# A change to a kernel

A Trainium2 kernel in raw Bass. Each change is traced through the code before it is run; then its result is given, and at the end why.

## The inputs

From the reference program:

~~~python
kernel_name = 'mk_conv_attn_hybrid_d4_conv_nchw128_r4_25f6aa'
~~~

The reference program's inputs, by name, type and shape:

~~~text
x: float32 [16, 32, 16, 16]
L0_conv_w_theta: float32 [4, 32]
L0_conv_w_phi: float32 [4, 32]
L0_conv_w_g: float32 [16, 32]
L0_conv_w_o: float32 [32, 16]
L0_conv_gamma: float32 [1]
L1_conv_gamma: float32 [32]
L1_conv_beta: float32 [32]
L1_conv_W_in: float32 [128, 32]
L1_conv_conv_w: float32 [64, 1, 4]
L1_conv_conv_b: float32 [64]
L1_conv_W_x: float32 [34, 64]
L1_conv_W_dt: float32 [64, 2]
L1_conv_b_dt: float32 [64]
L1_conv_A_log: float32 [64, 16]
L1_conv_D_skip: float32 [64]
L1_conv_W_out: float32 [32, 64]
L1_conv_W_p: float32 [32, 32]
L1_conv_b_p: float32 [32]
L1_conv_s1: float32 [1]
L1_conv_s2: float32 [1]
L2_attn_Wq: float32 [256, 32]
L2_attn_Wk: float32 [256, 32]
L2_attn_Wv: float32 [256, 32]
L2_attn_Wu: float32 [32, 256]
L2_attn_bu: float32 [32]
L2_ffn_router_w: float32 [32, 8]
L2_ffn_router_b: float32 [8]
L2_ffn_expert_w: float32 [8, 32, 32]
L2_ffn_expert_b: float32 [8, 32]
L3_attn_edge_index: int32 [2, 1048576]
L3_attn_edge_values: float32 [1048576]
L3_attn_positions: float32 [65536, 3]
L3_attn_qkv_w: float32 [32, 96]
L3_attn_qkv_b: float32 [96]
L3_attn_proj_w: float32 [32, 32]
L3_attn_proj_b: float32 [32]
L3_attn_gate_w: float32 [4, 1]
L3_attn_gate_b: float32 [4]
L3_ffn_ffn_w1: float32 [33, 19, 32, 128]
L3_ffn_ffn_b1: float32 [33, 19, 128]
L3_ffn_ffn_w2: float32 [33, 19, 128, 32]
L3_ffn_ffn_b2: float32 [33, 19, 32]
L3_ffn_wq: float32 [33, 19, 32, 32]
L3_ffn_wk: float32 [33, 19, 32, 32]
L3_ffn_wv: float32 [33, 19, 32, 32]
L3_ffn_wo: float32 [33, 19, 32, 32]
L3_ffn_attn_mask: bool [33, 19]
L3_ffn_ffn_mask: bool [33, 19]
~~~

## The kernel

This version passes the check below. Parts that the changes do not touch are left out, as marked.

~~~python
from contextlib import ExitStack
from itertools import islice
import concourse.bass as bass
from concourse import mybir
ALU = mybir.AluOpType
ACT = mybir.ActivationFunctionType
F32 = mybir.dt.float32
BF16 = mybir.dt.bfloat16
I32 = mybir.dt.int32
U32 = mybir.dt.uint32
U8 = mybir.dt.uint8
AX_X = mybir.AxisListType.X
AX_XY = mybir.AxisListType.XY
P = 128
C = 32
G = P // C
J = 4
N = 256
NT = J * N
HALF = 512
B = G * J
def broadcast_rows(ap, rows):
    return bass.AP(ap.tensor, ap.offset, [[0, rows]] + [list(x) for x in ap.ap])
def hybrid_kernel(nc, a, out):
    with ExitStack() as ctx:
        def sb(name, shape, dt=F32):
            return ctx.enter_context(nc.sbuf_tensor(name, shape, dt))
        def sem(name):
            return ctx.enter_context(nc.semaphore(name))
        ps = ctx.enter_context(nc.psum_tensor("ps", [P, 8, HALF], F32))
        def bank(k, n=1):
            return ps[:, k:k + n, :].rearrange("p a b -> p (a b)")
# ... lines 33 to 41 left out
        X = sb("X", [P, NT])
        xn = sb("xn", [P, NT])
        sq = sb("sq", [P, NT])
        rstd = sb("rstd", [P, NT])
# ... lines 46 to 66 left out
        S = 16
        PARTS = 3
        BC = PARTS * 2 * S
        w_rows = sb("w_rows", [P, 2, 2, S])
        pick_state = sb("pick_state", [BC, S, 2, 64], BF16)
        skip_diag = sb("skip_diag", [P, P])
        late = sb("late", [P, 32 * P])
        parts = late[0:BC, 0:J * HALF].bitcast(BF16)
        wout_nat = sb("wout_nat", [P, C])
        wout_t = sb("wout_t", [P, C])
        wout_m = sb("wout_m", [P, 1])
        work = sb("work", [P, 23 * NT])
        def area(at, n):
            return work[:, at * NT:(at + n) * NT]
        theta = area(0, 1)
        pool_w = area(1, 1)
        phi_bd = area(2, 1).rearrange("p (j g m) -> p j g m", j=J, g=G)
        gp_bd = area(3, 1).rearrange("p (j g m) -> p j g m", j=J, g=G)
        small = pool_w[:, 0:2 * N].rearrange("p (k j m) -> p k j m", k=2, j=J)
        pixels = lambda t, h: t[:, h * NT:(h + 1) * NT]
        att = area(4, 2)
        att_t = area(6, 2)
        vb = area(8, 1)
        mx0 = sb("mx0", [P, 32])
        sm0 = sb("sm0", [P, 32])
        rs0 = sb("rs0", [P, 32])
        TAPS = 4
        taps_in = area(21, 1)[:, 0:64 * TAPS].rearrange("p (d k) -> p d k", k=TAPS)
        w_taps = area(21, 1)[:, 256:256 + 2 * TAPS * 64].rearrange("p (v k d) -> p v k d", v=2, k=TAPS)
        skip_1 = area(21, 1)[:, 768:768 + P]
        skip_2 = area(21, 1)[:, 896:896 + P]
        u_act = area(5, 4)
        z_act = area(9, 4)
        dt_act = area(13, 4)
        dtu = area(17, 4)
        c_part = [area(1 + k, 1).bitcast(BF16)[:, 0:NT] for k in range(PARTS)]
        minus = sb("minus", [P, P], BF16)
        x1 = sb("x1", [P, J, N + TAPS - 1])
        x2 = sb("x2", [P, J, N + TAPS - 1])
        dA = sb("dA", [P, 2, NT])
        dBu = sb("dBu", [P, 2, NT])
        hst = sb("hst", [P, 2, NT])
# ... lines 109 to 117 stand in the diff
        bn6 = sb("bn6", [P, J, 6])
        bn2 = sb("bn2", [P, J, 2])
        rs4 = sb("rs4", [P, J])
        H2 = 8
        WT = N // C
        wq2 = sb("wq2", [C, H2, C])
        wk2 = sb("wk2", [C, H2, C])
        wv2 = sb("wv2", [C, H2, C])
        wu_nat = sb("wu_nat", [C, H2 * C])
        wu_t = sb("wu_t", [C, H2 * C])
        w_km = sb("w_km", [P, H2, P])
        w_vu = sb("w_vu", [P, H2 * C])
        b_u = sb("b_u", [P, 1])
        band = sb("band", [P, 3, C])
        older, upto, after = band[:, 0, :], band[:, 1, :], band[:, 2, :]
        idle_bf = sb("idle_bf", [P, HALF], BF16)
        zero_bf = sb("zero_bf", [P, P], BF16)
        qm = area(0, 8).rearrange("p (t h q) -> p t h q", h=H2, q=C)
        s2_buf = [area(8 + k, 1) for k in range(3)]
        pt_buf = [area(11 + k, 1) for k in range(2)]
        lu_buf = [area(13 + 2 * k, 2).rearrange("p (g m w q) -> p g m w q", g=G, m=WT, w=2) for k in range(2)]
        vm_buf = [area(19 + k, 1) for k in range(4)]
        PAD = C + N
        xpad = work[:, 17 * NT:17 * NT + J * PAD].rearrange("p (j t) -> p j t", t=PAD)
        UNITS = 2 * J
        SEGS = G * WT
        mx2 = sb("mx2", [P, 2, SEGS])
        sm2 = sb("sm2", [P, 2, SEGS])
        E2 = 8
        r_bd = sb("r_bd", [P, G, E2])
        e_bd = x1[:, :, :].rearrange("p j t -> p (j t)")[:, 0:NT].rearrange("p (e g c) -> p e g c", g=G, c=C)
        rb_all = sb("rb_all", [P, G, E2])
        THIRD = 3 * G * E2
        eb_bd = x2[THIRD:P, 0, 0:P]
        gate_t = area(13, 1)[THIRD:P, :]
        gate_parts = area(13, 1)[0:THIRD, 0:HALF].bitcast(BF16)
        pick_expert = area(18, 1)[0:THIRD, N:N + HALF].bitcast(BF16).rearrange("p (e g c) -> p e g c", e=E2, c=C)
        split = area(17, 1)[:, 0:3 * N // 2].bitcast(BF16).rearrange("p (t k e) -> p t k e", k=3, e=G * E2)
        rank = sb("rank", [P, E2])
        TT = 2 * J
# ... lines 158 to 180 left out
        cand_i = hC[:, 0, 0:SEG].bitcast(U32)
        cand = hC[:, 1, 0:SEG]
        k_a = hC[:, 1, SEG:2 * SEG].bitcast(I32)
        k_b = hC[:, 1, 2 * SEG:3 * SEG].bitcast(I32)
        k_key = hC[:, 1, 3 * SEG:4 * SEG].bitcast(I32)
# ... lines 186 to 202 left out
        col_hot = hC[:, 0, 0:SLOTS * C // 2].bitcast(BF16).rearrange("p (s c) -> p s c", c=C)
# ... lines 204 to 210 left out
        g_x = hC[:, 0, SLOTS * C // 2:SLOTS * C // 2 + GW].bitcast(I32)
        g_u = hC[:, 0, SLOTS * C // 2 + GW:SLOTS * C // 2 + 2 * GW]
# ... lines 213 to 244 left out
        vm3 = [flat2(hst), flat2(hC)]
        SC = G * BL * KN
        k3 = work[:, 6 * NT:6 * NT + J * BL * KN].rearrange("p (s k) -> p s k", k=KN)
        s3 = [work[:, 6 * NT + (j + 1) * SC:6 * NT + (j + 2) * SC] for j in range(J)]
# ... lines 249 to 320 left out
        gathered = sem("gathered")
# ... lines 322 to 388 left out
        act_chain = sem("act_chain")
        bd0_ready = sem("bd0_ready")
        first_ps = sem("first_ps")
        FIRST_PS = dict(theta=1, phi=2, g=3, logits=4, values=6, turned=7, out=9)
        first_sb = sem("first_sb")
        FIRST_SB = dict(theta=1, phi=2, g=3, values=4, exp=5, turned=7)
        pooled = sem("pooled")
        POOLED = dict(phi=1, phi_half=2, g=3)
        shifted0 = sem("shifted0")
        prob0 = sem("prob0")
        norm_in = sem("norm_in")
        centred = sem("centred")
        squared = sem("squared")
        variance = sem("variance")
        rstd_sb = sem("rstd_sb")
        bn_sb = sem("bn_sb")
        rs4_sb = sem("rs4_sb")
        normed = sem("normed")
        w1_dve = sem("w1_dve")
        win_sb = sem("win_sb")
        wdt_ps = sem("wdt_ps")
        x1_sb = sem("x1_sb")
        x12 = sem("x12")
        x2_sb = sem("x2_sb")
        taps_sb = sem("taps_sb")
        xz_ps = sem("xz_ps")
        uz_sb = sem("uz_sb")
        UZ = dict(u=1, z=3)
        dt_ps = sem("dt_ps")
        dt_parts = sem("dt_parts")
        dt_log = sem("dt_log")
        dt_sb = sem("dt_sb")
        dt_later = sem("dt_later")
        dtu_sb = sem("dtu_sb")
        w_rows_sb = sem("w_rows_sb")
        b_rows_ps = sem("b_rows_ps")
        b_rows_sb = sem("b_rows_sb")
        b_out = sem("b_out")
        b_in = [sem(f"b_in{k}") for k in range(4)]
        part_ps = sem("part_ps")
# ... lines 429 to 434 stand in the diff
        dbu_done = sem("dbu_done")
        scan_done = sem("scan_done")
        hc_done = sem("hc_done")
        gated = sem("gated")
        wp_ps = sem("wp_ps")
        x_new = sem("x_new")
        stored = sem("stored")
        block = ctx.enter_context(nc.Block())
        def load_w0(names):
            for g in range(G):
                r = slice(C * g, C * g + C)
                for k, name, rows in names:
                    yield nat0[C * g:C * g + rows, k, r], a["L0_conv_w_" + name]
        QUERY_KEY, VALUE = ((0, "theta", 4), (1, "phi", 4)), ((2, "g", 16),)
        def load_wo():
            for g in range(G):
                r = slice(C * g, C * g + C)
                yield nat0[r, 3, r], a["L1_conv_W_p"]
                yield wo_nat[r, C * g:C * g + 16], a["L0_conv_w_o"]
            yield gamma0[:, :], broadcast_rows(a["L0_conv_gamma"], P)
        def load_w1():
            over = lambda n, v: bass.AP(v.tensor, v.offset, [[0, n]] + [list(x) for x in v.ap])
            split = lambda n, t: t
            col = lambda v: v.rearrange("(c o) -> c o", o=1)
            for dst, name in ((ln_g, "gamma"), (ln_b, "beta"), (b_p[:, :], "b_p")):
                yield split(G, dst), over(G, col(a["L1_conv_" + name]))
            for g in range(G):
                r = slice(C * g, C * g + C)
                yield win_nat[r, :, :], a["L1_conv_W_in"].rearrange("(r e) c -> e r c", e=C)
                k = g % 2
                yield wout_nat[r, :], a["L1_conv_W_out"][:, C * k:C * k + C]
            yield taps_in.rearrange("p d k -> p (d k)"), \
                broadcast_rows(a["L1_conv_conv_w"].rearrange("d o k -> (d o k)"), P)
            yield s1[:, :], broadcast_rows(a["L1_conv_s1"], P)
            yield s2[:, :], broadcast_rows(a["L1_conv_s2"], P)
            for dst, name in ((conv_b, "conv_b"), (b_dt, "b_dt"), (d_skip, "D_skip")):
                yield split(2, dst[:, :]), over(2, col(a["L1_conv_" + name]))
            yield split(2, a_log[:, :]), over(2, a["L1_conv_A_log"])
            for v in range(2):
                r = slice(64 * v, 64 * v + 64)
# ... lines 475 to 491 left out
        n_ex = 16 * len(list(load_experts()))
# ... lines 493 to 511 left out
        n_w3 = 16 * len(list(load_w3()))
        n_w2 = 16 * len(list(load_w2()))
        n_w0 = 16 * len(list(load_w0(QUERY_KEY + VALUE)))
        n_wo = 16 * len(list(load_wo()))
        n_w1 = 16 * len(list(load_w1()))
# ... lines 517 to 569 left out
        def _(sp):
# ... lines 571 to 595 left out
            for r in range(PARTS):
                sp.wait_ge(part_round, r + 1)
                for j in range(J):
                    sp.dma_start(parts[2 * S * r:2 * S * (r + 1), j * NT:(j + 1) * NT],
                                 c_part[r][2 * S * j:2 * S * (j + 1), :]).then_inc(c_in, 16)
            sp.wait_ge(b_out, 16)
            late_weights = load_w3()
            for i in range(J * S):
                j, n = i // S, i % S
# ... lines 605 to 608 left out
                for v in range(2):
                    sp.dma_start(b_buf[i % 4][64 * v:64 * v + 64, :],
                                 broadcast_rows(b_dram[j, S * v + n, :], 64)).then_inc(b_in[i % 4], 16)
# ... lines 612 to 655 left out
        def _(pool):
# ... lines 657 to 718 left out
            for k in range(2):
                for v in range(2):
                    nc.gpsimd.tensor_scalar(w_rows[:, k, v, :], wx_t[:, 2 + k * S:2 + (k + 1) * S],
# ... lines 722 to 726 left out
            nc.gpsimd.tensor_copy(pick_state[:, :, :, :],
                                  diag[0:BC, :].rearrange("p (v n) -> p n v", v=2).unsqueeze(3)
                                  .to_broadcast([BC, S, 2, 64])).then_inc(w_rows_sb, 1)
# ... lines 730 to 744 left out
                link(nc.gpsimd.affine_select(out=upto[r, :], in_=upto[r, :], compare_op=ALU.is_ge,
                                             fill=0.0, base=0, pattern=[[1, C]], channel_multiplier=-1))
                link(nc.gpsimd.affine_select(out=after[r, :], in_=after[r, :], compare_op=ALU.is_gt,
                                             fill=0.0, base=0, pattern=[[-1, C]], channel_multiplier=1))
            pool.wait_ge(bd0_ready, 2)
            for t in (w_q3, w_k3, w_p3):
                link(nc.gpsimd.memset(t[:, :], 0.0))
            link(nc.gpsimd.memset(w_v3, 0.0))
            link(nc.gpsimd.memset(head_scale[:, :], float(C // H3) ** -0.5))
            for g in range(G):
                r = slice(C * g, C * g + C)
                link(nc.gpsimd.affine_select(out=head_scale[r, :], in_=head_scale[r, :],
                                             compare_op=ALU.is_ge, fill=0.0, base=0,
                                             pattern=[[-8, H3]], channel_multiplier=1))
                link(nc.gpsimd.affine_select(out=head_scale[r, :], in_=head_scale[r, :],
                                             compare_op=ALU.is_ge, fill=0.0, base=7,
                                             pattern=[[8, H3]], channel_multiplier=-1))
            nc.gpsimd.memset(b_v3[:, :], 0.0).then_inc(filled, 1)
            pool.wait_ge(filled, FILLED["w3"])
            nc.gpsimd.iota(rank[:, :], pattern=[[-1, E2]], base=E2, channel_multiplier=0,
                           allow_small_or_imprecise_dtypes=True).then_inc(filled, 1)
            def gather(i, done=gathered):
                nc.gpsimd.indirect_dma_start(
                    out=hit[:, i // C, 0, i % C:i % C + 1], out_offset=None,
                    in_=a["L3_attn_edge_values"].rearrange("(e o) -> e o", o=1),
                    in_offset=bass.IndirectOffsetOnAxis(ap=tab_i[:, i:i + 1], axis=0)).then_inc(done, 16)
            def state_input(i):
                j, n = i // S, i % S
                if i == 0:
                    pool.wait_ge(dtu_sb, 1)
                    pool.wait_ge(hot_used, 2)
                    pool.wait_ge(rows_sb, SLOTS // CHUNK)
                pool.wait_ge(b_in[i % 4], 32 * (i // 4 + 1))
                if i >= 2:
                    pool.wait_ge(scan_done, i - 1)
                nc.gpsimd.tensor_tensor(dBu[:, i % 2, :], dtu[:, j * NT:(j + 1) * NT], b_buf[i % 4],
                                        ALU.mult).then_inc(dbu_done, 1)
            def later_delta(j, quarter):
                r = slice(j * NT + quarter * N, j * NT + (quarter + 1) * N)
                pool.wait_ge(dt_log, j + 1)
# ... lines 785 to 790 stand in the diff
                if i + 2 < J * S:
                    state_input(i + 2)
                j, n = i // S, i % S
                if i == GATHER_STEPS[0]:
# ... lines 795 to 800 stand in the diff
            nc.gpsimd.memset(xpad[:, :, 0:C], 0.0).then_inc(filled, 1)
            def spaced_gather(i):
                pool.wait_ge(gathered, 16 * i)
                gather(i)
            for i in range(len(GATHER_STEPS), EARLY - 5):
                spaced_gather(i)
            pool.wait_ge(x_new, 2 * 2)
            pool.wait_ge(w_rows_sb, 1)
            pool.wait_ge(filled, FILLED["alone"])
            for v in range(2):
                nc.gpsimd.tensor_copy(pick_expert[:, :, 2 * v:2 * v + 2, :],
                                      pick_state[:, :, v, 0:C].rearrange("p (q e) c -> p e q c", e=E2))
            link(nc.gpsimd.memset(eb_bd, 0.0))
            nc.gpsimd.memset(e_bd, 0.0).then_inc(filled, 1)
            for i in range(EARLY - 5, EARLY):
                spaced_gather(i)
            pool.wait_ge(over_sb, 1)
            more = pool.value_load(over_i[0:1, 0:1], min_val=0, max_val=P)
            with pool.If(more > 0):
                pool.wait_ge(gathered, 16 * EARLY)
                with pool.Fori(0, EDGES // (P * GW)) as t:
                    for k, dst in ((0, g_row), (1, g_col)):
                        src = a["L3_attn_edge_index"][k, :].rearrange("(t p f) -> t p f", p=P, f=GW)
                        nc.gpsimd.dma_start(dst, src[bass.ds(t, 1), :, :].rearrange(
                            "o p f -> (o p) f")).then_inc(gen_in, 16)
                    pool.wait_ge(gen_done, t + 1)
                    pool.sem_inc(loop_passed, 1)
                pool.wait_ge(tab_dve, 2)
                for i in range(2 * C):
                    gather(i, gathered_again)
                pool.wait_ge(gathered_again, 16 * 2 * C)
            pairs = lambda s: s.rearrange("p (s k) -> p s k", k=C)
            def window_weights(u):
                pool.wait_ge(s2_scale, u + 1)
                nc.gpsimd.tensor_tensor(pairs(s2_buf[u % 3]), pairs(s2_buf[u % 3]),
                                        sm2[:, u % 2, :].unsqueeze(2).to_broadcast([P, SEGS, C]),
                                        ALU.mult).then_inc(s2_prob, 1)
            def window_bands(u):
                src = pt_buf[u % 2].rearrange("p (g m q) -> p g m q", g=G, m=WT)
                dst = lu_buf[u % 2]
                pool.wait_ge(p2_t, u + 1)
                if u >= 2:
                    pool.wait_ge(o2_ps, u - 1)
                nc.gpsimd.tensor_tensor(dst[:, :, :, 0, :], src,
                                        upto.unsqueeze(1).unsqueeze(1).to_broadcast([P, G, WT, C]), ALU.mult)
                nc.gpsimd.tensor_tensor(dst[:, :, 0:WT - 1, 1, :], src[:, :, 1:, :],
                                        after.unsqueeze(1).unsqueeze(1).to_broadcast([P, G, WT - 1, C]),
                                        ALU.mult).then_inc(p2_sb, 1)
            units_gathers = iter(range(EARLY, 2 * C))
            for u in range(UNITS):
                window_weights(u)
                if u >= 1:
                    window_bands(u - 1)
# ... lines 854 to 859 stand in the diff
            pool.wait_ge(hit_sb, 1)
            for k in range(2):
                nc.gpsimd.dma_start(bias_dram[k, :].rearrange("(s p c) -> p s c", s=2, c=C),
                                    hit[:, :, k, :]).then_inc(bias_out, 16)
            pool.wait_ge(bias_out, 32)
            for h in range(H3):
                for k, dst in ((0, wgt), (1, msk)):
                    nc.gpsimd.dma_start(dst[C * h:C * h + C, :, 0:C],
                                        bias_dram[k, :].rearrange("(b q c) -> q b c", b=BL, c=C)
                                        ).then_inc(bias_in, 16)
            pool.wait_ge(x_new, 2 * 3)
            nc.gpsimd.iota(code_base, pattern=[[-4 * NOPS, NB], [-4, NOPS]], base=4 * STEPS,
                           channel_multiplier=0, allow_small_or_imprecise_dtypes=True).then_inc(filled, 1)
            def block_weights(j):
                keys = s3[j].rearrange("p (s k) -> p s k", k=KN)
                a_ = a3[j].rearrange("p (s k) -> p s k", k=C)
                pool.wait_ge(s3_sums, j + 1)
                nc.gpsimd.tensor_tensor(a_, keys[:, :, 0:C], mx3[:, j, :].unsqueeze(2)
                                        .to_broadcast([P, G * BL, C]), ALU.add).then_inc(a3_node, 1)
                pool.wait_ge(a3_node, j + 1)
                nc.gpsimd.tensor_tensor(a_, a_, sm3[:, j, :].unsqueeze(2).to_broadcast([P, G * BL, C]),
                                        ALU.mult).then_inc(a3_sb, 1)
            for j in range(J - 1):
                block_weights(j)
        @block.scalar
        def _(act):
            def edge_floats(c):
                act.wait_ge(dma_e[c], 32)
                last = nc.scalar.activation(e_key[c], e_row[c], ACT.Copy, scale=-65536.0)
                if c > 0:
                    last = nc.scalar.activation(e_col[c].bitcast(F32), e_col[c], ACT.Copy)
                last.then_inc(row_sb, 1)
            act.wait_ge(filled, FILLED["nat"])
            for dst, src in load_w0(QUERY_KEY):
                nc.scalar.dma_start(dst, src).then_inc(dma_w0, 16)
            edge_floats(0)
            act.wait_ge(first_ps, FIRST_PS["theta"])
            nc.scalar.activation(theta, bank(0, 2), ACT.Copy).then_inc(first_sb, 1)
            act.wait_ge(filled, FILLED["bd"])
            for k, dst, groups in ((0, phi_bd, 2), (1, gp_bd, G)):
                act.wait_ge(pooled, POOLED["g" if k else "phi"])
                for g in range(groups):
                    r = slice(C * g, C * g + C)
                    last = nc.scalar.activation(dst[r, :, g, :], small[r, k, :, :], ACT.Copy)
# ... lines 904 to 906 left out
            nc.scalar.activation(vb, bank(0, 2), ACT.Copy).then_inc(first_sb, 1)
# ... lines 908 to 910 left out
            for h in range(2):
                act.wait_ge(first_ps, FIRST_PS["turned"] + h)
                nc.scalar.activation(pixels(att_t, h), bank(2 * h, 2), ACT.Copy).then_inc(first_sb, 1)
# ... lines 914 to 922 left out
            def norm_square(k, h):
                act.wait_ge(centred, 2 * k - 1 + h)
                nc.scalar.activation(sq[:, half(h)], bank(h), ACT.Square).then_inc(squared, 1)
# ... lines 926 to 947 left out
            def gate_input(q):
                part, jp = q // 2, q % 2
                dst = (u_act, z_act)[part][:, 2 * jp * NT:2 * (jp + 1) * NT].rearrange("p (j g t) -> p g j t", j=2, g=G)
# ... lines 951 to 963 left out
            def delta_parts(j):
                r = slice(j * NT, (j + 1) * NT)
# ... lines 966 to 971 left out
            def delta_log(j):
                r = slice(j * NT, (j + 1) * NT)
                act.wait_ge(dt_parts, j + 1)
                link(nc.scalar.activation(dt_act[:, r], dt_act[:, r], ACT.Exp, scale=-1.0))
                nc.scalar.activation(dt_act[:, r], dt_act[:, r], ACT.Ln, bias=1.0).then_inc(dt_log, 1)
            def round_part(r):
                act.wait_ge(part_ps, r + 1)
                nc.scalar.activation(c_part[r], bank(6, 2), ACT.Copy).then_inc(part_round, 1)
            delta_parts(0)
            delta_parts(1)
            delta_log(0)
            act.wait_ge(b_rows_ps, 1)
            nc.scalar.activation(b_rows, bank(4, 2), ACT.Copy).then_inc(b_rows_sb, 1)
            round_part(0)
            delta_parts(2)
            round_part(1)
            delta_parts(3)
            round_part(2)
            for j in range(1, J):
                delta_log(j)
            def state_decay(i):
                j, n = i // S, i % S
                if i == 0:
                    act.wait_ge(dA_zero, 1)
                    act.wait_ge(dt_sb, 1)
                elif n == 0:
                    act.wait_ge(dt_later, 4 * j)
                if i >= 2:
                    act.wait_ge(scan_done, i - 1)
                src = dt_act[:, j * NT:(j + 1) * NT].rearrange("p (b t) -> p b t", t=N)
                dst = dA_ps[i % 2].rearrange("p (b t) -> p b t", t=N)
                nc.scalar.activation(dst[:, :, 1:], src[:, :, 1:], ACT.Exp,
                                     scale=a_neg[:, n:n + 1]).then_inc(dA_sb, 1)
            state_decay(0)
            state_decay(1)
            act.wait_ge(planes_ps, 1)
            for k in range(2):
                last = nc.scalar.activation(planes[:, 2 * k:2 * k + 2, :], plane_pair(k), ACT.Copy)
            last.then_inc(planes_sb, 1)
            act.wait_ge(b_out, 16)
            act.wait_ge(planes_t, 1)
# ... lines 1013 to 1020 stand in the diff
            for g in range(G):
                r = slice(C * g, C * g + C)
                nc.scalar.activation(w_km[r, :, r], bank(6)[r, 0:H2 * C].rearrange("p (h c) -> p h c", c=C),
                                     ACT.Copy, scale=float(C) ** -0.5)
            nc.scalar.activation(w_vu[:, :], bank(7)[:, 0:H2 * C], ACT.Copy).then_inc(w2_sb, 1)
            norm_steps(3, eps5)
            def first_queries(h):
                act.wait_ge(qm_ps, h + 1)
                nc.scalar.activation(qm[:, 0:2 * WT, h, :], bank(4 + h).rearrange("p (t q) -> p t q", q=C),
                                     ACT.Copy).then_inc(qm_sb, 1)
            def query_pair(k):
                h, i = QM_PAIRS[k]
                act.wait_ge(qm_ps, 4 + k + 1)
                nc.scalar.activation(qm[:, 2 * WT * i:2 * WT * (i + 1), h:h + 2, :].rearrange("p t h q -> p h t q"),
                                     bank(6, 2).rearrange("p (h t q) -> p h t q", h=2, q=C),
                                     ACT.Copy).then_inc(qm_sb, 1)
            def window_keys(u):
                act.wait_ge(s2_ps, u + 1)
                if u >= 3:
                    act.wait_ge(p2_t, u - 2)
                nc.scalar.activation(s2_buf[u % 3].rearrange("p (s k) -> p s k", k=C),
                                     bank(0, 4).rearrange("p (s w k) -> p s w k", w=2, k=C)[:, :, 1, :],
                                     ACT.Copy).then_inc(s2_copied, 1)
            for h in range(4):
                first_queries(h)
            window_keys(0)
            for u in range(UNITS):
                if u < 3:
                    query_pair(2 * u)
                act.wait_ge(s2_shifted, u + 1)
                nc.scalar.activation(s2_buf[u % 3], s2_buf[u % 3], ACT.Exp).then_inc(s2_exp, 1)
                if u < UNITS - 1:
                    window_keys(u + 1)
                if u < 3:
                    query_pair(2 * u + 1)
            norm_steps(4, eps5)
            act.wait_ge(lg_shifted, 1)
            nc.scalar.activation(gate[:, :, :], gate[:, :, :], ACT.Exp).then_inc(lg_exp, 1)
            for h in range(2):
                act.wait_ge(gate_ps, h + 1)
                nc.scalar.activation(gate_parts[:, half(h)], bank(h)[0:THIRD, :], ACT.Copy,
                                     scale=-1.0).then_inc(gate_copied, 1)
            nc.scalar.activation(gate_t, bank(0, 2)[THIRD:P, :], ACT.Copy).then_inc(gate_copied, 1)
            norm_steps(5, eps5)
            act.wait_ge(dma_w3, n_w3)
            link(nc.scalar.activation(b_qh[:, :], head_scale[:, :], ACT.Copy, scale=b_q3[:, :]))
# ... lines 1067 to 1080 left out
            def block_out(j):
                act.wait_ge(o3_ps, j + 1)
                nc.scalar.activation(o3[:, j * N:(j + 1) * N], bank(4 + j % 2)[:, 0:N],
                                     ACT.Copy).then_inc(o3_sb, 1)
# ... lines 1085 to 1096 left out
            with ExitStack() as nest:
                i = every_step(nest, act, active)
                code, attends, feeds = step_flags(act, active)
                with act.If(attends > 0):
                    hold(act, attn_pe, ATTN_PE * i + 1)
                    nc.scalar.activation(q4, bank(0, 2), ACT.Copy).then_inc(attn_act, 1)
                    hold(act, attn_pe, ATTN_PE * i + 2)
                    nc.scalar.activation(v4.rearrange("p (g t) -> p g t", g=G), ps[:, 4:8, 0:N],
                                         ACT.Copy).then_inc(attn_act, 1)
# ... lines 1106 to 1114 left out
                    nc.scalar.activation(y4, bank(2, 2), ACT.Copy).then_inc(attn_act, 1)
                with act.Else():
                    act.sem_inc(attn_act, ATTN_ACT)
                with act.If(feeds > 0):
                    hold(act, dma_b1, 16 * i + 16)
                    for g in range(2):
                        hold(act, ffn_pe, FFN_PE * i + g + 1)
                        nc.scalar.activation(hid[:, g * NT:(g + 1) * NT], bank(2 * g, 2), ACT.Relu,
# ... lines 1123 to 1132 left out
        def _(dve):
            link = chained(dve, dve_chain)
            V = nc.vector
            EH = NT
# ... lines 1137 to 1287 left out
                for k in range(k3_ - 2, -1, -1):
                    link(V.scalar_tensor_tensor(number, number, float(1 << SYMBOL), symbols[:, :, k, :],
                                                ALU.mult, ALU.add))
                link(V.tensor_tensor(number, number, base.unsqueeze(2).to_broadcast([P, G, 2 * C]), ALU.add))
                link(V.scalar_tensor_tensor(number, weights, 0.0, number, ALU.is_gt, ALU.mult))
                return V.tensor_reduce(dst, number.rearrange("p g c -> p c g"), AX_X, ALU.max)
            sort_slots(k_key.bitcast(F32), SLOTS // 8, link)
            link(V.tensor_reduce(over[:, 0:1], cand.rearrange("p (s e) -> p s e", e=8)[:, :, 7:8]
                                 .rearrange("p s e -> p (s e)"), AX_X, ALU.max))
            link(V.tensor_scalar(over[:, 0:1], over[:, 0:1], FAR, None, ALU.add))
            link(V.tensor_reduce(over[:, 1:2], k_key.bitcast(F32), AX_X, ALU.max))
            link(V.tensor_tensor(over[:, 0:1], over[:, 0:1], over[:, 1:2], ALU.max))
            link(V.tensor_scalar(over[:, 0:1], over[:, 0:1], 0.0, None, ALU.is_gt))
            link(V.tensor_scalar(weight[:, :], weight[:, :], 23, None, ALU.logical_shift_left))
            slot_fields(SLOTS, p_base[:, 0:1], link).then_inc(cols_sb, 1)
            dve.wait_ge(cols_sb, 1)
            for q in range(SLOTS // CHUNK):
                if q >= 2:
                    dve.wait_ge(hot_used, q - 1)
                if q < 2:
                    weigh_planes(V, q % 2, q)
                    hot_rows(q % 2, q).then_inc(rows_sb, 1)
                else:
                    dve.wait_ge(dt_log, 1)
                    V.tensor_tensor(dt_act[:, 0:NT], dt_act[:, 0:NT], dtu[:, 0:NT], ALU.add).then_inc(dt_sb, 1)
                    dve.wait_ge(dt_sb, 1)
                    V.tensor_tensor(dtu[:, 0:NT], dt_act[:, 0:NT], u_act[:, 0:NT], ALU.mult).then_inc(dtu_sb, 1)
                    dve.wait_ge(dt_parts, J)
                    dve.wait_ge(b_rows_sb, 1)
                    V.memset(dA_ps[0][:, 0:NT:N], 0.0)
                    V.memset(dA_ps[1][:, 0:NT:N], 0.0).then_inc(dA_zero, 1)
                    hot_rows(q % 2, q).then_inc(rows_sb, 1)
                    weigh_planes(V, q % 2, q).then_inc(rows_sb, 1)
            def state_scan(i):
                k = i % 2
                dve.wait_ge(dbu_done, i + 1)
                dve.wait_ge(dA_sb, i + 1)
                if i == 1:
                    dve.wait_ge(planes_ps, 1)
                if i == 2:
# ... lines 1328 to 1333 stand in the diff
                r = slice(j * NT, (j + 1) * NT)
                dve.wait_ge(y_ps, S * (j + 1))
                V.tensor_tensor(z_act[:, r], z_act[:, r], bank(6, 2), ALU.mult).then_inc(gated, 1)
            state_scan(0)
            for i in range(J * S):
                j, n = i // S, i % S
                k = i % 2
                if i + 1 < J * S:
                    state_scan(i + 1)
                if i == 0:
                    dve.wait_ge(turned_sb, 1)
                    V.tensor_copy(over_i[:, :], bank(7)[0:1, HALF - 1:HALF]).then_inc(over_sb, 1)
                dve.wait_ge(scan_done, i + 1)
# ... lines 1347 to 1353 stand in the diff
                if n == 0 and j > 0:
                    gate_group(j - 1)
            gate_group(J - 1)
            dve.wait_ge(dma_w2, n_w2)
            V.transpose(wu_t[:, :], wu_nat[:, :]).then_inc(wu_ready, 1)
            for h in range(2):
                link(norm_half(2, h, xn))
                V.tensor_scalar(xn[:, half(h)], xn[:, half(h)], ln_g, ln_b, ALU.mult,
                                ALU.add).then_inc(normed, 1)
            for h in range(2):
                dve.wait_ge(wp_ps, h + 1)
                V.scalar_tensor_tensor(X[:, half(h)], bank(4 + h), b_p[:, :], X[:, half(h)], ALU.add,
                                       ALU.add).then_inc(x_new, 1)
            more = dve.value_load(over_i[0:1, 0:1], min_val=0, max_val=P)
            with dve.If(more > 0):
                flink = chained(dve, gen_frame)
                dve.wait_ge(gathered, 16 * EARLY)
                flink(V.memset(tab[:, :], 0.0))
                GEN = 45
                with dve.Fori(0, EDGES // (P * GW)) as t:
                    inside = [0]
                    def glink(ins):
                        inside[0] += 1
                        ins.then_inc(gen_chain, 1)
                        dve.wait_ge(gen_chain, GEN * t + inside[0])
                        dve.sem_inc(loop_passed, 1)
                    dve.wait_ge(gen_in, 32 * t + 32)
                    glink(V.tensor_tensor(g_x, g_row, g_col, ALU.bitwise_xor))
                    glink(V.scalar_tensor_tensor(g_u, g_x, 8.0, g_row, ALU.mult, ALU.max))
                    glink(V.scalar_tensor_tensor(k_b[:, 0:GW], g_row, float(C), g_x, ALU.mult, ALU.add))
                    glink(V.tensor_scalar(k_b[:, 0:GW], k_b[:, 0:GW], CELLS - 1, 13, ALU.bitwise_and,
                                          ALU.logical_shift_left))
                    glink(V.tensor_copy(k_a[:, 0:GW], rows_at[:, 0:GW]))
                    glink(V.tensor_tensor(k_b[:, 0:GW], k_b[:, 0:GW], k_a[:, 0:GW], ALU.bitwise_or))
                    glink(V.tensor_scalar(k_a[:, 0:GW], g_u, float(N), -1.0, ALU.is_lt, ALU.mult))
                    glink(V.tensor_scalar(k_b[:, 0:GW], k_b[:, 0:GW], 1 << 30, None, ALU.bitwise_or))
                    glink(V.tensor_tensor(k_key[:, 0:GW], k_b[:, 0:GW], k_a[:, 0:GW], ALU.bitwise_and))
                    sort_slots(k_key[:, 0:GW].bitcast(F32), GW // 8, glink)
                    glink(slot_fields(GW, p_base[:, 1:2], glink))
                    hot_rows(0, 0)
# ... lines 1394 to 1628 left out
            with ExitStack() as nest:
# ... lines 1630 to 1659 left out
                with dve.If(feeds > 0):
                    hold(dve, dma_b1, 16 * i + 16)
                    for g in range(2, G):
                        hold(dve, ffn_pe, FFN_PE * i + g + 1)
                        V.tensor_scalar(hid[:, g * NT:(g + 1) * NT], bank(2 * g, 2), b1_4, 0.0, ALU.add,
# ... lines 1665 to 1687 left out
        def _(pe):
# ... lines 1689 to 1750 left out
            def channel_variance(k):
                for h in range(2):
                    pe.wait_ge(squared, 2 * k - 1 + h)
                    one_half(2, averager[:, :], sq, h).then_inc(variance, 1)
# ... lines 1755 to 1807 left out
            for j in range(J):
                if j % 2 == 0:
                    pe.wait_ge(uz_sb, UZ["z"] + j // 2)
                both_halves((4, 6, 0, 2)[j], w_dt[:, :], u_act[:, j * NT:(j + 1) * NT]).then_inc(dt_ps, 1)
            def state_rows(k, at):
                for h in range(2):
                    for j in range(J):
                        last = T.matmul(bank(at + h)[2 * S * j:2 * S * (j + 1), :],
                                        w_rows[:, k, :, :].rearrange("p v n -> p (v n)"),
                                        u_act[:, j * NT + h * HALF:j * NT + (h + 1) * HALF], start=True,
# ... lines 1818 to 1821 left out
                for h in range(2):
                    last = T.matmul(bank(6 + h), minus[:, :], c_part[r - 1][:, half(h)], start=False,
                                    stop=r == PARTS - 1, skip_group_check=True)
                last.then_inc(part_ps, 1)
            pe.wait_ge(dt_parts, 1)
            state_rows(0, 4).then_inc(b_rows_ps, 1)
            pe.wait_ge(dt_parts, 2)
            state_rows(1, 6).then_inc(part_ps, 1)
            for r in range(1, PARTS):
                part_left(r)
            pe.wait_ge(dt_parts, J)
            pe.wait_ge(part_round, PARTS)
            clear_planes()
            pe.wait_ge(cols_sb, 1)
            T.matmul(bank(7)[0:1, HALF - 1:HALF], over[:, 0:1], one_col[:, :], start=True, stop=True,
                     skip_group_check=True)
            def take_chunk(q):
                ends = q == SLOTS // CHUNK - 1
                pe.wait_ge(rows_sb, q + 2 if ends else q + 1)
                put_chunk(q % 2, ends).then_inc(planes_ps if ends else hot_used, 1)
            for q in range(SLOTS // CHUNK):
                take_chunk(q)
            pe.wait_ge(planes_sb, 1)
            turn_planes().then_inc(planes_t, 1)
            def spread_c(i):
                j, n = i // S, i % S
                if i == 0:
                    pe.wait_ge(c_in, 16 * PARTS * J)
                    pe.wait_ge(turned_sb, 1)
                for h in range(2):
                    last = T.matmul(bank(2 + h), pick_state[:, n, :, :].rearrange("p v i -> p (v i)"),
                                    parts[:, j * NT + h * HALF:j * NT + (h + 1) * HALF],
                                    start=True, stop=True)
                last.then_inc(c_ps, 1)
            def add_state(i):
                j, n = i // S, i % S
                if n == 0:
                    if j > 0:
                        pe.wait_ge(gated, j)
                    for h in range(2):
# ... lines 1862 to 1867 stand in the diff
                last.then_inc(y_ps, 1)
# ... lines 1869 to 1874 stand in the diff
            pe.wait_ge(scan_done, J * S - 1)
            for h in range(2):
                for w, src in ((skip_1, x1), (skip_2, x2)):
                    T.matmul(bank(h), w, src[:, 2 * h:2 * h + 2, TAPS - 1:], start=(src is x1), stop=False,
                             skip_group_check=True)
            add_state(J * S - 1)
            pe.wait_ge(gated, J)
            for b in range(B):
                j, g = b // G, b % G
                last = T.matmul(bank(j // 2)[C * g:C * g + C, N * (j % 2):N * (j % 2) + N], wout_t[:, :],
                                z_act[:, b * N:(b + 1) * N], start=False, stop=True, skip_group_check=True)
                if b % 8 == 7:
                    last.then_inc(centred, 1)
            channel_variance(2)
            pe.wait_ge(dma_w2, n_w2)
            pe.wait_ge(wu_ready, 1)
            for h in range(H2):
                for g in range(G):
                    r = slice(C * g, C * g + C)
                    T.matmul(bank(6)[r, C * h:C * h + C], wq2[:, h, :], wk2[:, h, :], start=True, stop=True)
                    last = T.matmul(bank(7)[r, C * h:C * h + C], wv2[:, h, :], wu_t[:, C * h:C * h + C],
                                    start=True, stop=True)
            last.then_inc(w2_ps, 1)
            for h in range(2):
                pe.wait_ge(normed, h + 1)
                one_half(4, bd0[:, 3, :], xn, h).then_inc(wp_ps, 1)
            def stream_norm(k, news, free):
                for h in range(2):
                    pe.wait_ge(x_new, 2 * news - 1 + h)
                    one_half(0, centerer[:, :], X, h).then_inc(centred, 1)
                keep_warm(1, free)
                for h in range(2):
                    pe.wait_ge(squared, 2 * k - 1 + h)
                    one_half(2, averager[:, :], sq, h).then_inc(variance, 1)
                keep_warm(6, free)
            pe.wait_ge(over_sb, 1)
            more = pe.value_load(over_i[0:1, 0:1], min_val=0, max_val=P)
            with pe.If(more > 0):
                pe.wait_ge(w2_sb, 1)
                with pe.Fori(0, EDGES // (P * GW)) as t:
# ... lines 1915 to 2094 left out
            def last_variance(h):
                pe.wait_ge(squared, 2 * 6 - 1 + h)
                one_half(2, averager[:, :], sq, h).then_inc(variance, 1)
# ... lines 2098 to 2117 left out
            with ExitStack() as nest:
# ... lines 2119 to 2160 left out
                with pe.If(feeds > 0):
# ... lines 2162 to 2173 left out
                    for g in (0, 2, 1, 3):
# ... lines 2175 to 2178 left out
                        for h in range(2):
                            last = T.matmul(bank(h)[C * g:C * g + C, :], w2_4,
                                            hid[:, g * NT + h * HALF:g * NT + (h + 1) * HALF],
# ... lines 2182 to 2219 left out
~~~

## The check

Each version is built for the chip and then run in the instruction-level simulator with its race detector on. The run must end, and the outputs must be finite and agree with the reference within bounds. A version can fail by a data race, a semaphore race, a deadlock, NaN or inf, wrong values, a read of memory that it has not written, or a refusal by the build. The simulator fills memory that was never written with NaN and refuses most reads of bytes that still belong to an earlier tile.

## Change 1, to the kernel above

~~~diff
--- before.py
+++ after.py
@@ -109,9 +109,11 @@
         h_buf = [hst[:, 1, :], hst[:, 0, :], area(22, 1)]
         hC = sb("hC", [P, 2, NT])
         b_sb = sb("b_sb", [P, 2, NT])
-        EARLY = 2 * C - 11
-        GATHER_STEPS = [4, 5, 7, 8, 10, 11, 13, 14, 15] + \
-            [S * j + n for j in (1, 2) for n in range(14) if n % 3] + list(range(3 * S, J * S))
+        EARLY = 2 * C - 24
+        GATHER_STEPS = list(range(5, J * S, 2))
+        SHARE_STEPS = list(range(6, J * S, 2))
+        POOL_COLS = (128, 128, 128, 224)
+        c_sb = [sq[:, k * 256:(k + 1) * 256] for k in range(3)]
         b_buf = [b_sb[:, 0, :], area(4, 1), dA[:, 0, :], dA[:, 1, :]]
         b_rows = area(0, 1)
         b_dram = nc.dram_tensor("b_rows_all", [J, 2 * S, NT], F32, kind="Internal").ap()
@@ -429,6 +431,8 @@
         part_round = sem("part_round")
         c_in = sem("c_in")
         c_ps = sem("c_ps")
+        c_copied = sem("c_copied")
+        hc_pool = sem("hc_pool")
         y_ps = sem("y_ps")
         dA_zero = sem("dA_zero")
         dA_sb = sem("dA_sb")
@@ -785,6 +789,14 @@
                 nc.gpsimd.tensor_tensor(dt_act[:, r], dt_act[:, r], dtu[:, r], ALU.add).then_inc(dt_later, 1)
                 pool.wait_ge(dt_later, 4 * (j - 1) + quarter + 1)
                 link(nc.gpsimd.tensor_tensor(dtu[:, r], dt_act[:, r], u_act[:, r], ALU.mult))
+            def state_share(i):
+                k = SHARE_STEPS.index(i)
+                w = POOL_COLS[i // S]
+                pool.wait_ge(scan_done, i + 1)
+                pool.wait_ge(c_copied, k + 1)
+                pool.wait_ge(y_ps, i - 1)
+                nc.gpsimd.tensor_tensor(hC[:, i % 2, NT - w:], h_buf[i % 3][:, NT - w:], c_sb[k % 3][:, 0:w],
+                                        ALU.mult).then_inc(hc_pool, 1)
             state_input(0)
             state_input(1)
             for i in range(J * S):
@@ -795,6 +807,8 @@
                     pool.wait_ge(tab_dve, 1)
                 if i in GATHER_STEPS:
                     gather(GATHER_STEPS.index(i))
+                if i in SHARE_STEPS:
+                    state_share(i)
                 if j + 1 < J and n % 3 == 0 and n < 12:
                     later_delta(j + 1, n // 3)
             assert J * S == 2 * C
@@ -854,6 +868,9 @@
                 for i in islice(units_gathers, 2 if u % 3 == 1 else 1):
                     gather(i)
             window_bands(UNITS - 1)
+            for i in units_gathers:
+                pool.wait_ge(gathered, 16 * (i - 1))
+                gather(i)
             pool.wait_ge(gathered, 16 * 2 * C)
             nc.gpsimd.tensor_tensor(hit[:, :, 0, :], hit[:, :, 0, :], hit[:, :, 1, :],
                                     ALU.mult).then_inc(hit_sb, 1)
@@ -1013,8 +1030,17 @@
             for k in range(2):
                 last = nc.scalar.activation(turned[:, 2 * k:2 * k + 2, :], plane_pair(k), ACT.Copy)
             last.then_inc(turned_sb, 1)
+            def state_out(i):
+                k = SHARE_STEPS.index(i)
+                w = POOL_COLS[i // S]
+                act.wait_ge(c_ps, i + 1)
+                if k >= 3:
+                    act.wait_ge(hc_pool, k - 2)
+                nc.scalar.activation(c_sb[k % 3][:, 0:w], bank(2, 2)[:, NT - w:], ACT.Copy).then_inc(c_copied, 1)
             for i in range(2, J * S):
                 state_decay(i)
+                if i - 1 in SHARE_STEPS:
+                    state_out(i - 1)
             norm_steps(2, eps5)
             act.wait_ge(w2_ps, 1)
             act.wait_ge(filled, FILLED["w2"])
@@ -1328,6 +1354,8 @@
                     dve.wait_ge(planes_t, 1)
                 if i >= 3:
                     dve.wait_ge(hc_done, i - 2)
+                if i - 3 in SHARE_STEPS:
+                    dve.wait_ge(hc_pool, SHARE_STEPS.index(i - 3) + 1)
                 V.tensor_tensor_scan(h_buf[i % 3], dA_ps[k], dBu[:, k, :], 0.0, ALU.mult,
                                      ALU.add).then_inc(scan_done, 1)
             def gate_group(j):
@@ -1347,7 +1375,11 @@
                 dve.wait_ge(c_ps, i + 1)
                 if i >= 2:
                     dve.wait_ge(y_ps, i - 1)
-                V.tensor_tensor(hC[:, k, :], h_buf[i % 3], bank(2, 2), ALU.mult).then_inc(hc_done, 1)
+                if i in SHARE_STEPS:
+                    dve.wait_ge(c_copied, SHARE_STEPS.index(i) + 1)
+                cols = NT - POOL_COLS[j] if i in SHARE_STEPS else NT
+                V.tensor_tensor(hC[:, k, 0:cols], h_buf[i % 3][:, 0:cols], bank(2, 2)[:, 0:cols],
+                                ALU.mult).then_inc(hc_done, 1)
                 if i == 1:
                     link(planes_to_table(tab[:, :], g_base[:, 0, :], link, turned, table_at))
                     table_indices(link).then_inc(tab_dve, 1)
@@ -1862,6 +1894,8 @@
                         T.matmul(bank(6 + h), skip_diag[:, :],
                                  u_act[:, j * NT + h * HALF:j * NT + (h + 1) * HALF], start=True, stop=False)
                 pe.wait_ge(hc_done, i + 1)
+                if i in SHARE_STEPS:
+                    pe.wait_ge(hc_pool, SHARE_STEPS.index(i) + 1)
                 for h in range(2):
                     last = T.matmul(bank(6 + h), ident[:, :], hC[:, i % 2, h * HALF:(h + 1) * HALF],
                                     start=False, stop=(n == S - 1))
@@ -1869,6 +1903,8 @@
             for i in range(J * S):
                 if i >= 1:
                     pe.wait_ge(hc_done, i)
+                if i - 1 in SHARE_STEPS:
+                    pe.wait_ge(c_copied, SHARE_STEPS.index(i - 1) + 1)
                 spread_c(i)
                 if i >= 1:
                     add_state(i - 1)
~~~

### Trace

1. Hunks in order.
 - Constants: EARLY 53 to 40; GATHER_STEPS becomes 5,7,…,63; SHARE_STEPS 6,8,…,62; POOL_COLS; `c_sb` is three 256-column slices of `sq`.
 - Semaphores `c_copied` and `hc_pool`.
 - Pool: `state_share`, and its call in the step loop.
 - Pool: a closing loop over `units_gathers`, waiting on `gathered`.
 - ACT: `state_out`, the last `w` columns of `bank(2, 2)`, in PSUM bank 3, to `c_sb`.
 - DVE: the scan waits on `hc_pool`; the hC product narrows to `cols` and waits on `c_copied`.
 - PE: `add_state` waits on `hc_pool`; the step loop waits on `c_copied`.

2. Gather counts. The old list has 9+18+16 = 43 steps; then 43..47, 48..52, and 11 in the unit loop: 64. The new list has 30 steps, then `range(30, 35)` and `range(35, 40)`. The unit loop takes 2 at u=1,4,7 and 1 elsewhere, 11 in all: 40..50. The closing loop takes 51..63. Every index is gathered once, and `pool.wait_ge(gathered, 16 * 2 * C)` waits for 1024. Coverage is right.

3. Does the first gather still follow the table? `if i == GATHER_STEPS[0]` now fires at 5 and waits `tab_dve` 1. DVE produces that in its iteration 1, which needs scans 0 to 2 and no Pool step beyond early inputs. No cycle forms.

4. Columns. Step 6: w = 128, Pool writes hC[:, 0, 896:1024], DVE writes 0:896. Step 62: w = 224, Pool 800:1024, DVE 0:800. The ranges are disjoint and complete. `c_sb` slots hold 256 columns, so 224 fits. Odd steps use hC[:,1] in full.

5. Is `c_sb` written before it is read, and reused safely? ACT writes slot k%3 with `.then_inc(c_copied, 1)`; Pool waits `c_copied` k+1. At k=3 (step 12) ACT waits `hc_pool` 1, the reader of slot 0 at k=0; at k=28 it waits 26, which is share 25, slot 1. Both are the correct previous reader. ACT calls `state_out(i - 1)` for i up to 63, so step 62 is covered. The next norm's write of `sq` follows `centred` from PE, which follows every `add_state`, hence every `hc_pool`. Aliases of `sq` in left-out lines cannot be checked.

6. hC reuse. Pool at step 6 overwrites hC[:,0] of step 4. It waits `y_ps` >= 5, met after add_state(4). PE reads step 6 after `hc_done` 7 and `hc_pool` 1. At step 62, `y_ps` >= 61 follows add_state(60). This closes.

7. h_buf reuse. Scan 9 overwrites h_buf[0], which Pool reads at step 6; `if i - 3 in SHARE_STEPS` waits `hc_pool` 1. Scan 63 overwrites slot 0, read at step 60, and waits for share index 27, value 28. Closed.

8. PSUM banks 2 and 3. PE writes them in spread_c(6), giving `c_ps` 7; ACT reads; DVE waits `c_copied` 1 before its own read, so the two readers never overlap. This matters because the Trainium skill's PSUM page counts two readers on one bank and quadrant as a collision. spread_c(7) waits `hc_done` 7 and `c_copied` 1. Pool reads only the SBUF copy, so it touches no PSUM.

9. Is there a cycle at step 6? DVE hc(6) needs `c_copied` 1, from ACT after state_decay(7), which needs scan_done 6, and `c_ps` 7, which needs hc(5). Neither needs hc(6). Pool state_share(6) needs scan 6, that copy and add_state(4); PE reaches add_state(4) in iteration 5. Scan 9 needs dBu 9, issued in Pool iteration 7, after share 6. Scan 7 needs dBu 7, from iteration 5. Middle trip, step 16: state_decay(16) waits `dt_later` 4, filled in Pool iterations 0, 3, 6 and 9. Last, step 62: act iteration 63 runs decay(63) after scan_done 62, then copies. Nothing waits on itself.

10. `c_copied` comes from one in-order ACT stream and `hc_pool` from Pool tensor ops, each followed through a chain of waits; each counted value names one prefix. Pool's reads and writes stay on matching partitions, so the unsynchronised Q7 cores add nothing here.

11. The overflow branch. Pool and DVE wait `16 * EARLY` = 640, all 40 gathers issued up to there, and Pool issues no more before that branch. Consistent.

12. The older `spaced_gather(i)` waits `16 * i` when exactly i gathers were issued: i=30 waits 480 of 480. That value has one meaning, all landed.

13. The closing loop: `pool.wait_ge(gathered, 16 * (i - 1))` then `gather(i)`. At i=51, gathers 0..50 are issued, 51 of them, worth 816. The wait asks for 800. Gathers 40..50 were issued in the unit loop with no wait on `gathered` between them, so as many as 11 may be in flight. Which increments meet 800? Any fifty of the gathers, or a mix of partial increments from the two last: 49 complete with 50 outstanding, 50 complete with 49 outstanding, or 8 engine counts from each.

14. Could queue order fix which increments meet it? All gathers go out on the Pool queue. The Trainium skill's DMA page says nothing orders DMAs across the sixteen engines, that only the full count means landed, and that two DMAs in flight sharing a semaphore can satisfy a wait for the earlier one early. So the value 800 does not identify gather 49. At i=52 the wait is 816 of 832, and so on to i=63, 992 of 1008: thirteen waits of this form.

15. Does wrong data follow? The wait only throttles issue; gather 51 writes its own column of `hit`, and the consumer waits for 1024. Values are therefore safe. The semaphore use itself is ambiguous, though: increments of gather i-1 are unordered with the wait that they may satisfy. The visible DMA waits otherwise ask for full totals or use a semaphore per slot (`b_in[i % 4]`, `dma_e[c]`).

16. Weighing. The shared product is ordered at every new access; its riskiest, Pool's read of h_buf, closes on `dve.wait_ge(hc_pool, SHARE_STEPS.index(i - 3) + 1)`. The only fault found is the partial `gathered` wait, first met at i=51. Whether the detector takes same-queue Pool DMAs as ordered is the uncertainty; if it does, the version passes. The forecast is a semaphore race on `gathered`, with a pass as the close alternative.

Verdict before the run: it fails with a semaphore race (chance of passing: 42 in 100).

### Result

The version failed with a semaphore race.

~~~text
SemaphoreRace: Pool (I-1536) waits for semaphore $134 gathered >= 800, which can be met by Pool (I-1224) (incremented it to 640), Pool (I-1459) (incremented it to 656), Pool (I-1467) (incremented it to 672), Pool (I-1470) (incremented it to 688), Pool (I-1478) (incremented it to 704), Pool (I-1487) (incremented it to 720), Pool (I-1496) (incremented it to 736), Pool (I-1499) (incremented it to 752), Pool (I-1508) (incremented it to 768), Pool (I-1517) (incremented it to 784), Pool (I-1526) (incremented it to 800) and also by Pool (I-1459) (incremented it to 656), Pool (I-1467) (incremented it to 672), Pool (I-1470) (incremented it to 688), Pool (I-1478) (incremented it to 704), Pool (I-1487) (incremented it to 720), Pool (I-1496) (incremented it to 736), Pool (I-1499) (incremented it to 752), Pool (I-1508) (incremented it to 768), Pool (I-1517) (incremented it to 784), Pool (I-1526) (inc
~~~

## Trying a fix

Step 13 found it: I-1536 is the closing loop's wait at i=51. Gather 50 is already issued, so 816 is outstanding against a wait for 800, and gathers 40 to 50 are unordered. The wait must ask for `16 * i`, as `spaced_gather` does. The message is cut.

~~~diff
--- before.py
+++ after.py
@@ -870,5 +870,5 @@
             window_bands(UNITS - 1)
             for i in units_gathers:
-                pool.wait_ge(gathered, 16 * (i - 1))
+                pool.wait_ge(gathered, 16 * i)
                 gather(i)
             pool.wait_ge(gathered, 16 * 2 * C)
~~~

At i=51 the wait is 816 with exactly 51 gathers issued, and at i=63 it is 1008 with 63, so each value needs every increment issued so far. Gather i is issued after its wait, and the final 1024 counts all 64. No wait asks for more than was issued, so no deadlock arises. The remaining risk is a fault the first one hid, such as an alias of `sq` in a left-out line. Chance of passing: 88 in 100.

The patched version passed the check.

The pass confirms that waiting for `16 * i` removes the ambiguity (the patched version was not run on a chip). The patch cures it and gives up the overlap of gather i-1 with gather i in the closing loop, for i from 51 to 63. In the cause, "816 is outstanding" is wrong: 816 is the total issued, and `spaced_gather(39)` has waited for 624 of it. The printed code shows no other place to mend.

## Why change 1 failed

The deciding rule, that a wait must not be met by different sets of increments, comes from the message; the Trainium skill's DMA page gives the ground, since nothing orders DMAs across the 16 engines. Before the change, `units_gathers` ended within the unit loop, and the wait after it asked for the full total.

On a chip the early wait only lets a gather start sooner; each gather writes its own column of `hit`, and the reader waits for 1024. By the code, only the checker objects.

The trace in hindsight. Steps 13 and 14 decided it, and the real cause was reached. Recounted: 30 + 5 + 5 + 11 + 13 = 64 gathers; thirteen loop waits from 800 to 992.

Step 2's counts hold: `n % 3` keeps 9 values below 14 for each of two j, so the old list has 9+18+16 = 43 steps. Step 13 is false in "as many as 11 may be in flight": `spaced_gather(39)` waits only for gathers 0 to 38, so outside the overflow branch gather 39 may be outstanding too and the number is 12, as the message's first set, which begins at 640, agrees. Its "Any fifty of the gathers" is too wide for the same reason.

The result settles the doubt in step 16: increments of Pool-queue gathers are not treated as ordered by issue. The patched version's pass supports the ordering in steps 4 to 9 in the simulator. Step 5 left aliases of `sq` to omitted lines.

To carry over. When a throttling wait is added to DMAs that share one semaphore, count what has been issued by that wait: a target below that total can be met by different sets of completions, unless each DMA left out of the count is ordered after the wait or after the completions that it counts.
